# A change to a kernel

A Trainium2 kernel in raw Bass. Each change is traced through the code before it is run; then its result is given, and at the end why.

## The inputs

The reference program's inputs, by name, type and shape:

~~~text
x: float32 [32, 64, 512]
ctx_4096: float32 [32, 64, 512]
g_xattn: float32 [1]
g_ffn: float32 [1]
L0_xattn_Wq: float32 [4096, 512]
L0_xattn_Wk: float32 [1024, 512]
L0_xattn_Wv: float32 [1024, 512]
L0_xattn_Wd: float32 [512, 4096]
L0_ffn_qweight: int32 [512, 384]
L0_ffn_weight_scale: float32 [512, 1]
L0_ffn_weight_zero_point: float32 [512, 1]
L0_ffn_bias: float32 [512]
~~~

## The kernel

This version passes the check below. Parts that the changes do not touch are left out, as marked.

~~~python
from contextlib import ExitStack
import concourse.bass as bass
# ... lines 3 to 8 stand in the diff
AX = mybir.AxisListType
P = 128
B, S, D = 32, 64, 512
HEADS, GROUPS, DK = 32, 8, 128
HPG = HEADS // GROUPS
KC = D // P
TOKENS = B * S
BT = 512
BLOCKS = TOKENS // BT
TILES = BT // P
BPB = BT // S
PAIRS = HPG // 2
HI, LO = 0, 1
# ... lines 22 to 39 stand in the diff
        def sb(name, shape, dt=F32):
            return stack.enter_context(nc.sbuf_tensor(name, shape, dt))
        def bank(name):
            return stack.enter_context(nc.psum_tensor(name, [P, BT], F32))
        def sem(name):
            return stack.enter_context(nc.semaphore(name))
        xacc = sb("xacc", [P, BLOCKS * TILES, D])
        xT = sb("xT", [P, 2, KC, TOKENS], F16)
        cT = sb("cT", [P, 2, KC, TOKENS], F16)
        raw_q = sb("raw_q", [P, HPG, KC, DK])
        raw_k = sb("raw_k", [P, KC, DK])
        raw_v = sb("raw_v", [P, KC, DK])
        raw_d = sb("raw_d", [P, HPG, D])
        wq = sb("wq", [P, 2, HPG, KC, DK], F16)
        wk = sb("wk", [P, 2, KC, DK], F16)
        wv = sb("wv", [P, 2, KC, DK], F16)
# ... lines 56 to 65 left out
        c_raw = shared[:, :].rearrange("p (s n) -> p s n", s=2)
# ... lines 67 to 74 left out
        ident = sb("ident", [P, P], F16)
# ... lines 76 to 78 left out
        row_inv = sb("row_inv", [P, PAIRS, BPB])
# ... lines 80 to 110 stand in the diff
        av = [bank("av0"), bank("av1")]
        ps = bank("ps")
        pp = bank("pp")
        x0_ld = [sem(f"x0_ld{i}") for i in range(TILES)]
        x_ld = [sem(f"x_ld{i}") for i in range(BLOCKS)]
        c_ld = [sem(f"c_ld{i}") for i in range(BLOCKS)]
        g_ld = sem("g_ld")
        wq0_ld = [sem(f"wq0_ld{i}") for i in range(HPG)]
        wq_ld = sem("wq_ld")
        wkv_ld = sem("wkv_ld")
        wd_ld = sem("wd_ld")
# ... lines 122 to 124 left out
        const_0 = sem("const_0")
# ... lines 126 to 138 stand in the diff
        f_ok = sem("f_ok")
        wq_hi, wq_lo = sem("wq_hi"), sem("wq_lo")
# ... lines 141 to 155 stand in the diff
        k_mm, k_hi, k_lo = sem("k_mm"), sem("k_hi"), sem("k_lo")
# ... lines 157 to 174 left out
        def wait(eng, s, count):
            if not isinstance(count, int) or count > 0:
                eng.wait_ge(s, count)
# ... lines 178 to 185 left out
        def following(g, tb):
# ... lines 187 to 192 stand in the diff
            return (BLOCKS + tb - 1) * TILES if last and tb > 0 else None
        def ffn_bank(t):
            return (py if t < TILES else pa)[t % 2]
        def toks(tb):
            return slice(tb * BT, (tb + 1) * BT)
        block = stack.enter_context(nc.Block())
        @block.sync
        def _(sp):
            def load_x(tb):
# ... lines 202 to 209 stand in the diff
                             wqT[g].rearrange("p (h k n) -> p h k n", h=HPG, k=KC)).then_inc(wq_ld, 16)
            def load_kv(g):
                sp.dma_start(raw_k[:, :, :], wkT[g].rearrange("p (k n) -> p k n", k=KC)).then_inc(wkv_ld, 16)
                sp.dma_start(raw_v[:, :, :], wvT[g].rearrange("p (k n) -> p k n", k=KC)).then_inc(wkv_ld, 16)
            def load_d(g):
                sp.dma_start(raw_d[:, :, :], wdT[g].rearrange("p (h n) -> p h n", h=HPG)).then_inc(wd_ld, 16)
            def duplicate_v(m, par):
                sp.wait_ge(v_hi, m + 1)
                sp.wait_ge(v_lo, m + 1)
                for half in range(2):
                    for src in range(2):
                        sp.dma_start(v_dup[half * S:(half + 1) * S, par, src::2, :, :],
                                     v_nat[src * S:(src + 1) * S, :, :, :]).then_inc(v_dup_ld[par], 16)
            for t in range(TILES):
                sp.dma_start(xacc[:, t, :], x[t]).then_inc(x0_ld[t], 16)
# ... lines 225 to 237 stand in the diff
            duplicate_v(0, 0)
            load_ctx(3)
            def step(g, tb, first, last):
                _, tbm, m = following(g, tb)
                if not last and tb == 0:
# ... lines 243 to 246 left out
                    sp.wait_ge(wv_hi, g + 1)
                    sp.wait_ge(wv_lo, g + 1)
                    load_q(g + 1)
                    load_kv(g + 1)
                    sp.wait_ge(wd_hi, 4 * (g + 1))
# ... lines 252 to 259 stand in the diff
                    sp.dma_start(ff_rows[:, BIAS_ROW, :], bias.partition_broadcast(P)).then_inc(ff_ld, 16)
                if not (last and tb == BLOCKS - 1):
                    duplicate_v(m, tbm % 2)
# ... lines 263 to 269 left out
            groups(sp, step)
            for tb in range(BLOCKS):
                store(tb)
            sp.wait_ge(stored, 16 * BLOCKS * TILES)
        @block.gpsimd
# ... lines 275 to 281 stand in the diff
                pool.wait_ge(const_ok, half + 1)
# ... lines 283 to 300 stand in the diff
                pool.wait_ge(x_hi, t + 1)
                pool.tensor_tensor(xh[:, t % SLOTS, LO, :], xn[:, t % SLOTS, :], xh[:, t % SLOTS, HI, :],
# ... lines 303 to 309 stand in the diff
                    ins.then_inc(rs_ok, 1)
                    pool.wait_ge(rs_ok, count)
                for i in range(3):
                    y = rs[:, i, :]
                    chained(pool.tensor_tensor(rs_t[:, :], y, y, ALU.mult))
                    chained(pool.tensor_tensor(rs_t[:, :], rs_t[:, :], half_var[:, :], ALU.mult))
                    chained(pool.tensor_scalar(rs_t[:, :], rs_t[:, :], 1.5, 1.0 if i < 2 else XN_SCALE,
                                               ALU.add, ALU.mult))
                    chained(pool.tensor_tensor(rs[:, i + 1, :] if i < 2 else rstd[:, :], rs_t[:, :], y, ALU.mult))
            def residual(t):
# ... lines 320 to 322 left out
                pool.tensor_tensor(xacc[:, t, :], xacc[:, t, :], ff_rows[:, BIAS_ROW, :], ALU.add).then_inc(xb_ok, 1)
            def ffn_add(t):
                pool.wait_ge(xr_ok, t + 1)
# ... lines 326 to 358 stand in the diff
                        ffn_add(t)
                if ln is not None:
                    ln_rstd(ln // TILES)
                    if last and tb == BLOCKS - 1:
                        for t in range(TILES, 2 * TILES):
# ... lines 364 to 373 stand in the diff
                            ln_rstd(2 * BLOCKS - 1)
# ... lines 375 to 381 left out
        def _(act):
            def split_ctx(tb, chunks=range(KC)):
                if 0 in chunks:
                    act.wait_ge(c_ld[tb], 16)
                    act.wait_ge(c_mul_ok, tb + 1)
# ... lines 387 to 396 stand in the diff
                act.wait_ge(w_mul_ok, count)
                act.activation(wk[:, HI, :, :], raw_k[:, :, :], ACT.Copy, scale=w_mul[:, 1:2]).then_inc(wk_hi, 1)
            def split_wv(g):
                act.activation(wv[:, HI, :, :], raw_v[:, :, :], ACT.Copy, scale=w_mul[:, 2:3]).then_inc(wv_hi, 1)
# ... lines 401 to 404 left out
            def q_part(m, h):
                act.wait_ge(q_mm, 4 * m + h + 1)
                act.activation(q[:, HI, :, h, :], pa[h % 2][:, :].rearrange("p (b s) -> p b s", b=BPB), ACT.Copy,
                               scale=Q_SCALE).then_inc(q_hi, 1)
            def k_part(m):
                act.wait_ge(k_mm, m + 1)
                act.activation(k[:, HI, :], pa[0][:, :], ACT.Copy, scale=K_SCALE).then_inc(k_hi, 1)
            def v_part(m, par):
                act.wait_ge(v_mm, m + 1)
                wait(act, v_dup_ld[1 - par], 32 * (m + par))
                act.activation(v_nat[:, :, HI, :], pa[1][:, :].rearrange("p (t n) -> p t n", t=TILES), ACT.Copy,
                               scale=K_SCALE).then_inc(v_hi, 1)
# ... lines 417 to 437 left out
            def av_part(n, j):
                act.wait_ge(av_mm, 4 * n + j + 1)
                for bb in range(2):
                    at = (2 * j + bb) * S
                    last = act.activation(att[:, HI, :, at:at + S],
# ... lines 443 to 476 stand in the diff
                gm, tbm, m = following(g, tb)
                ahead = not (last and tb == BLOCKS - 1)
                reweigh = tb == 2 and not last
                ln = ln_tiles(tb, first, last)
# ... lines 481 to 503 left out
                if ahead:
                    k_part(m)
                p_transposed(n, 1)
                av_part(n, 0)
# ... lines 508 to 518 stand in the diff
                    ln_out(ln)
                    ln_hi(ln + SLOTS, last)
# ... lines 521 to 530 left out
            ln_hi(t0 + SLOTS, True)
            for t in range(1, TILES):
# ... lines 533 to 590 stand in the diff
                dve.tensor_scalar(f_y[:, cols], c_pow[:, cols], w_now[:, 1:2], tgy[:, 0:1],
                                  ALU.mult, ALU.mult).then_inc(f_ok, 1)
                dve.wait_ge(f_ok, count)
            def lo_part(out, in0, scale, hi, done):
                dve.scalar_tensor_tensor(out=out, in0=in0, scalar=scale, in1=hi,
                                         op0=ALU.mult, op1=ALU.subtract).then_inc(done, 1)
            def split_wq(g, h):
                dve.wait_ge(wq_hi, 4 * g + h + 1)
                lo_part(wq[:, LO, h, :, :], raw_q[:, h, :, :], w_mul[:, 0:1], wq[:, HI, h, :, :], wq_lo)
            def split_wk(g):
                dve.wait_ge(wk_hi, g + 1)
                lo_part(wk[:, LO, :, :], raw_k[:, :, :], w_mul[:, 1:2], wk[:, HI, :, :], wk_lo)
            def split_wv(g):
                dve.wait_ge(wv_hi, g + 1)
                lo_part(wv[:, LO, :, :], raw_v[:, :, :], w_mul[:, 2:3], wv[:, HI, :, :], wv_lo)
# ... lines 606 to 609 left out
            def q_part(m, h):
                dve.wait_ge(q_hi, 4 * m + h + 1)
                lo_part(q[:, LO, :, h, :], pa[h % 2][:, :].rearrange("p (b s) -> p b s", b=BPB), Q_SCALE,
                        q[:, HI, :, h, :], q_lo)
            def k_part(m):
                dve.wait_ge(k_hi, m + 1)
                lo_part(k[:, LO, :], pa[0][:, :], K_SCALE, k[:, HI, :], k_lo)
            def v_part(m):
                dve.wait_ge(v_hi, m + 1)
                lo_part(v_nat[:, :, LO, :], pa[1][:, :].rearrange("p (t n) -> p t n", t=TILES), K_SCALE,
                        v_nat[:, :, HI, :], v_lo)
# ... lines 621 to 644 left out
            def av_part(n, j):
                dve.wait_ge(av_hi, 4 * n + j + 1)
                for bb in range(2):
                    at = (2 * j + bb) * S
                    last = dve.scalar_tensor_tensor(
# ... lines 650 to 666 left out
            def ln_stats(tb, second):
                call = tb + (BLOCKS if second else 0)
# ... lines 669 to 672 left out
                dve.tensor_scalar(var_e[:, :], mv[:, :, 1], LN_EPS, None, ALU.add).then_inc(seed_ok, 1)
                dve.tensor_scalar(half_var[:, :], mv[:, :, 1], LN_EPS, -0.5, ALU.add, ALU.mult).then_inc(seed_ok, 1)
                dve.wait_ge(seed_ok, 4 * call + 2)
                dve.tensor_scalar(rs_bits[:, :], var_e[:, :].bitcast(I32), 1, None,
                                  ALU.logical_shift_right).then_inc(seed_ok, 1)
# ... lines 678 to 695 stand in the diff
                word, shift = ((0, 0), (0, 6), (1, 0), (2, 0))[j]
                dve.tensor_scalar(xn[:, j % 2, :].bitcast(I32), ff_raw[:, word, :], shift, 63,
                                  ALU.logical_shift_right, ALU.bitwise_and).then_inc(ffw_int, 1)
# ... lines 699 to 709 left out
            def ffn_zero(t):
                dve.wait_ge(xb_ok, t + 1)
                dve.wait_ge(x_hi, BLOCKS * TILES + t + 1)
                dve.scalar_tensor_tensor(out=xacc[:, t, :], in0=ff_rows[:, ZERO_ROW, :], scalar=x_sum[:, t:t + 1],
                                         in1=xacc[:, t, :], op0=ALU.mult, op1=ALU.add).then_inc(xr_ok, 1)
            def ffn_scaled(t):
                wait(dve, out_pool, t - len(xs) + 1)
# ... lines 717 to 725 stand in the diff
                dve.tensor_tensor(xacc[:, t, :], xacc[:, t, :], xs[t % len(xs)], ALU.add).then_inc(out_dve, 1)
# ... lines 727 to 774 stand in the diff
                ahead = not (last and tb == BLOCKS - 1)
                reweigh = tb == 2 and not last
                ln = ln_tiles(tb, first, last)
                final = last and tb == BLOCKS - 1
# ... lines 779 to 784 stand in the diff
                scores(n, tb, 0)
                if first and tb in (1, 2):
                    ctx_scale(tb + 1)
                if first and tb < 2:
# ... lines 789 to 792 left out
                    ffn_scaled(1)
# ... lines 794 to 799 stand in the diff
                if ahead:
                    q_part(m, 1)
# ... lines 802 to 804 left out
                    ffn_scaled(3)
# ... lines 806 to 820 stand in the diff
                    ffn_scaled(4)
# ... lines 822 to 837 left out
                for j in range(TILES):
# ... lines 839 to 843 left out
                    if ln is not None and j == 0:
                        for t in range(SLOTS):
# ... lines 846 to 859 stand in the diff
                            split_wq(g + 1, 2 * j + 1)
                        elif j == 2:
                            split_wk(g + 1)
                            split_wv(g + 1)
# ... lines 864 to 892 left out
        def _(pe):
# ... lines 894 to 902 left out
            def q_unit(gm, tbm, m, h, in_first):
                pe.wait_ge(wq_hi, 4 * gm + h + 1)
                pe.wait_ge(wq_lo, 4 * gm + h + 1)
                if h == 0:
                    if in_first:
                        pe.wait_ge(xT_ok, TILES * (tbm + 1))
                    wait(pe, k_hi, m)
                    wait(pe, k_lo, m)
                elif h == 1:
                    wait(pe, v_hi, m)
                    wait(pe, v_lo, m)
                else:
                    pe.wait_ge(q_hi, 4 * m + h - 1)
                    pe.wait_ge(q_lo, 4 * m + h - 1)
                product(pa[h % 2][:, :], lambda a, i: wq[:, a, h, i, :], lambda b, i: xT[:, b, i, toks(tbm)],
                        KC).then_inc(q_mm, 1)
            def k_unit(gm, tbm, m, in_first):
                pe.wait_ge(wk_hi, gm + 1)
                pe.wait_ge(wk_lo, gm + 1)
                pe.wait_ge(q_hi, 4 * m + 3)
                pe.wait_ge(q_lo, 4 * m + 3)
# ... lines 924 to 930 stand in the diff
                if 0 in tiles:
                    pe.wait_ge(wv_hi, gm + 1)
# ... lines 933 to 941 left out
            def score_unit(n, p):
# ... lines 943 to 948 left out
                for b in range(BPB):
                    for a, c in PASSES:
                        last = pe.matmul(ps[:, b * S:(b + 1) * S],
                                         q[:, a, b, 2 * p:2 * p + 2, :].rearrange("p e s -> p (e s)"),
# ... lines 953 to 962 stand in the diff
                                        pr[:, p, b, :, :].rearrange("p c s -> p (c s)"), ident[:, :])
                last.then_inc(pT_mm, 1)
# ... lines 965 to 977 left out
            def y_unit(g, n, j):
# ... lines 979 to 983 left out
                wait(pe, y_ok, 4 * n + j - 1)
                product(py[j % 2][:, :], lambda a, h: att[:, a, h, j * P:(j + 1) * P],
# ... lines 986 to 992 stand in the diff
                bank16 = av[t % 2][:, :].bitcast(F16)
                for c in (HI, LO):
                    for i in range(KC):
                        if t < BLOCKS * TILES:
                            part = xh[:, t % SLOTS, c, i * P:(i + 1) * P]
                        else:
                            part = xh[:, t % SLOTS, c, :].rearrange("p (i j) -> p j i", j=KC)[:, i, :]
# ... lines 1000 to 1002 left out
            def ffn_unit(t, n):
# ... lines 1004 to 1013 left out
                if t not in (TILES, TILES + 1):
                    wait(pe, f_scaled, t - 1)
                for i in range(KC):
                    for a in (HI, LO):
# ... lines 1018 to 1034 stand in the diff
                ahead = not (last and tb == BLOCKS - 1)
# ... lines 1036 to 1041 stand in the diff
                    ffn_unit(1, n)
# ... lines 1043 to 1048 stand in the diff
                if final:
# ... lines 1050 to 1052 left out
                if ahead:
# ... lines 1054 to 1060 stand in the diff
                    k_unit(gm, tbm, m, in_first)
                p_transpose(n, 1)
# ... lines 1063 to 1129 left out
~~~

## The check

Each version is built for the chip and then run in the instruction-level simulator with its race detector on. The run must end, and the outputs must be finite and agree with the reference within bounds. A version can fail by a data race, a semaphore race, a deadlock, NaN or inf, wrong values, a read of memory that it has not written, or a refusal by the build. The simulator fills memory that was never written with NaN and refuses most reads of bytes that still belong to an earlier tile.

## Change 1, to the kernel above

~~~diff
--- before.py
+++ after.py
@@ -3,6 +3,7 @@
 from concourse import mybir
 F32 = mybir.dt.float32
 F16 = mybir.dt.float16
+BF16 = mybir.dt.bfloat16
 I32 = mybir.dt.int32
 ALU = mybir.AluOpType
 ACT = mybir.ActivationFunctionType
@@ -22,18 +23,21 @@
 PASSES = ((HI, HI), (HI, LO), (LO, HI))
 SLOTS = 3
 FFN_POOL_TILES = BLOCKS * TILES - 3
-WARM_UP = 16
+DVE_LO = (2, 3, 28, 29, 30, 31)
+C0_DVE = (2, 3)
+WARM_UP = (4, 8)
 LN_EPS = 1e-5
 XN_SCALE = 2.0 ** 8
-W_SCALE = 2.0 ** 12
-Q_SCALE = 2.0 ** -15
-K_SCALE = 2.0 ** -20
+W_BOUND = 2.0 ** 15
+Q_SCALE = 2.0 ** -12
+K_SCALE = 2.0 ** -15
 P_SCALE = 2.0 ** 10
 AV_SCALE = 2.0 ** -10
-SCORE_UNSCALE = 1.0 / (XN_SCALE * W_SCALE * Q_SCALE * W_SCALE * W_SCALE * K_SCALE) * DK ** -0.5
-Y_UNSCALE = 1.0 / (W_SCALE * W_SCALE * K_SCALE * W_SCALE)
+SCORE_UNSCALE = 1.0 / (XN_SCALE * W_BOUND * Q_SCALE * W_BOUND * W_BOUND * K_SCALE) * DK ** -0.5
+Y_UNSCALE = 1.0 / (W_BOUND * W_BOUND * K_SCALE * W_BOUND)
 MASKED = -3.0e38
-EXPONENT = 0x7F800000
+BOUND_BITS = float(65 << 23)
+FACTOR_BITS = float(204 << 23)
 RSQRT_MAGIC = 0x5F3759DF
 def build(nc, x, ctxT, wqT, wkT, wvT, wdT, g_x, g_f, qw, w_scale, w_zero, bias, out):
     with ExitStack() as stack:
@@ -80,31 +84,30 @@
         gates = sb("gates", [P, 2])
         tg = sb("tg", [P, 2])
         tgy = sb("tgy", [P, 1])
-        head_max = sb("head_max", [P, HPG])
-        w_max = sb("w_max", [P, 4])
-        w_all = sb("w_all", [P, 4])
-        w_grd = sb("w_grd", [P, 4])
-        w_pow = sb("w_pow", [P, 4])
-        w_inv = sb("w_inv", [P, 4])
-        w_mul = sb("w_mul", [P, 4])
+        ones = sb("ones", [P, 1])
+        junk = sb("junk", [P, 2 * D], BF16)
+        w_ss = sb("w_ss", [P, 6])
+        w_exp = sb("w_exp", [P, 4], I32)
+        w_two = sb("w_two", [P, 2, 4])
+        w_pow, w_mul = w_two[:, 0, :], w_two[:, 1, :]
         w_prod = sb("w_prod", [P, 2])
         w_now = sb("w_now", [P, 2])
         f_score = sb("f_score", [P, BLOCKS])
         f_y = sb("f_y", [P, BLOCKS])
-        c_max = sb("c_max", [P, BLOCKS])
-        c_all = sb("c_all", [P, BLOCKS])
-        c_grd = sb("c_grd", [P, BLOCKS])
-        c_pow = sb("c_pow", [P, BLOCKS])
-        c_inv = sb("c_inv", [P, BLOCKS])
-        c_mul = sb("c_mul", [P, BLOCKS])
+        c_ss = sb("c_ss", [P, 2 * BLOCKS])
+        c_exp = sb("c_exp", [P, BLOCKS], I32)
+        c_two = sb("c_two", [P, 2, BLOCKS])
+        c_pow, c_mul = c_two[:, 0, :], c_two[:, 1, :]
         bn = sb("bn", [P, TILES, 6])
         mv = sb("mv", [P, TILES, 2])
-        var_e = sb("var_e", [P, TILES])
-        half_var = sb("half_var", [P, TILES])
+        ln_small = sb("ln_small", [P, 5, TILES])
+        var_e = ln_small[:, 0, :]
+        half_var = ln_small[:, 1, :]
         rs_bits = sb("rs_bits", [P, TILES], I32)
         rs = sb("rs", [P, 3, TILES])
-        rs_t = sb("rs_t", [P, TILES])
-        rstd = sb("rstd", [P, TILES])
+        rs_t = ln_small[:, 2, :]
+        rs_u = ln_small[:, 3, :]
+        rstd = ln_small[:, 4, :]
         x_sum = sb("x_sum", [P, BLOCKS * TILES])
         pa = [bank("pa0"), bank("pa1")]
         py = [bank("py0"), bank("py1")]
@@ -126,13 +129,10 @@
         const_ok = sem("const_ok")
         tanh_ok = sem("tanh_ok")
         tgy_ok = sem("tgy_ok")
-        head_max_ok = sem("head_max_ok")
-        w_max_ok = sem("w_max_ok")
-        w_max_seen = sem("w_max_seen")
-        w_red_ok = sem("w_red_ok")
-        w_grd_ok = sem("w_grd_ok")
+        w_ss_ok = sem("w_ss_ok")
+        w_nm = sem("w_nm")
+        w_exp_ok = sem("w_exp_ok")
         w_pow_ok = sem("w_pow_ok")
-        w_inv_ok = sem("w_inv_ok")
         w_mul_ok = sem("w_mul_ok")
         w_prod_ok = sem("w_prod_ok")
         w_now_ok = sem("w_now_ok")
@@ -141,15 +141,15 @@
         wk_hi, wk_lo = sem("wk_hi"), sem("wk_lo")
         wv_hi, wv_lo = sem("wv_hi"), sem("wv_lo")
         wd_hi, wd_lo = sem("wd_hi"), sem("wd_lo")
-        c_max_ok, c_red_ok, c_grd_ok, c_pow_ok, c_inv_ok, c_mul_ok = [
-            sem(s) for s in ("c_max_ok", "c_red_ok", "c_grd_ok", "c_pow_ok", "c_inv_ok", "c_mul_ok")]
-        c_hi, c_scaled, c_lo = sem("c_hi"), sem("c_scaled"), sem("c_lo")
+        c_ss_ok, c_nm, c_exp_ok, c_pow_ok, c_mul_ok = [
+            sem(s) for s in ("c_ss_ok", "c_nm", "c_exp_ok", "c_pow_ok", "c_mul_ok")]
+        c_hi, c_scaled, c_lo, c0_lo = sem("c_hi"), sem("c_scaled"), sem("c_lo"), sem("c0_lo")
         bn_ok = sem("bn_ok")
         mv_ok = sem("mv_ok")
         seed_ok = sem("seed_ok")
-        rs_ok = sem("rs_ok")
+        rs_ok, rs0_ok = sem("rs_ok"), sem("rs0_ok")
         xn_ok = sem("xn_ok")
-        x_hi, x_lo = sem("x_hi"), sem("x_lo")
+        x_hi, x_lo, xd_lo = sem("x_hi"), sem("x_lo"), sem("xd_lo")
         xT_mm = sem("xT_mm")
         xT_ok = sem("xT_ok")
         q_mm, q_hi, q_lo = sem("q_mm"), sem("q_hi"), sem("q_lo")
@@ -187,6 +187,15 @@
             return (g, tb + 1, 4 * g + tb + 1) if tb + 1 < BLOCKS else (g + 1, 0, 4 * g + BLOCKS)
         def scales(g):
             return g + 3
+        def squares(g):
+            return 6 * (g + 1)
+        def wait_x_lo(eng, t):
+            if t in DVE_LO:
+                eng.wait_ge(xd_lo, DVE_LO.index(t) + 1)
+            elif t >= 0:
+                eng.wait_ge(x_lo, t + 1 - sum(u < t for u in DVE_LO))
+        def c_pool(tb, kc):
+            return KC * tb + kc + 1 - (len(C0_DVE) if tb > 0 else 0)
         def ln_tiles(tb, first, last):
             if first and tb < 2:
                 return (tb + 2) * TILES
@@ -202,8 +211,10 @@
                 sp.dma_start(xacc[:, tb * TILES:(tb + 1) * TILES, :],
                              x[tb * TILES:(tb + 1) * TILES].rearrange("t p d -> p t d")).then_inc(x_ld[tb], 16)
             def load_ctx(tb):
-                wait(sp, c_scaled, KC * (tb - 1))
-                wait(sp, c_lo, KC * (tb - 1))
+                if tb > 1:
+                    sp.wait_ge(c_hi, KC * (tb - 1))
+                    sp.wait_ge(c_lo, c_pool(tb - 2, KC - 1 - (len(C0_DVE) if tb == 2 else 0)))
+                    sp.wait_ge(c0_lo, len(C0_DVE))
                 sp.dma_start(c_raw[:, tb % 2, :], ctxT[tb]).then_inc(c_ld[tb], 16)
             def load_q(g):
                 sp.dma_start(raw_q[:, :, :, :],
@@ -225,13 +236,13 @@
             for h in range(HPG):
                 sp.dma_start(raw_q[:, h, :, :],
                              wqT[0][:, h * D:(h + 1) * D].rearrange("p (k n) -> p k n", k=KC)).then_inc(wq0_ld[h], 16)
-            load_x(1)
             load_ctx(0)
             load_kv(0)
+            load_x(1)
+            load_ctx(1)
             load_d(0)
             sp.dma_start(gates[:, 0:1], g_x.partition_broadcast(P)).then_inc(g_ld, 16)
             sp.dma_start(gates[:, 1:2], g_f.partition_broadcast(P)).then_inc(g_ld, 16)
-            load_ctx(1)
             load_x(2)
             load_x(3)
             load_ctx(2)
@@ -252,8 +263,8 @@
                     sp.wait_ge(wd_lo, 4 * (g + 1))
                     load_d(g + 1)
                 if last and tb == 0:
-                    sp.wait_ge(c_scaled, KC * BLOCKS)
-                    sp.wait_ge(c_lo, KC * BLOCKS)
+                    sp.wait_ge(c_hi, KC * BLOCKS)
+                    sp.wait_ge(c_lo, c_pool(BLOCKS - 1, KC - 1))
                     sp.dma_start(ff_raw, qw.rearrange("c p n -> p c n")).then_inc(ff_ld, 16)
                     sp.dma_start(ff_rows[:, ZERO_ROW, :], w_zero.partition_broadcast(P)).then_inc(ff_ld, 16)
                     sp.dma_start(ff_rows[:, SCALE_ROW, :], w_scale.partition_broadcast(P)).then_inc(ff_ld, 16)
@@ -275,7 +286,8 @@
         def _(pool):
             pool.memset(ident[:, :], 0.0).then_inc(const_0, 1)
             pool.memset(mask[:, :, :], 0.0).then_inc(const_0, 1)
-            pool.wait_ge(const_0, 2)
+            pool.memset(ones[:, :], 1.0).then_inc(const_0, 1)
+            pool.wait_ge(const_0, 3)
             pool.affine_select(out=ident[:, :], in_=ident[:, :], compare_op=ALU.not_equal, fill=1.0, base=0,
                                pattern=[[-1, P]], channel_multiplier=1).then_inc(const_ok, 1)
             for half in range(2):
@@ -283,18 +295,9 @@
                 rows = mask[half * S:(half + 1) * S, 0, :]
                 pool.affine_select(out=rows, in_=rows, compare_op=ALU.is_ge, fill=MASKED, base=0,
                                    pattern=[[-1, S]], channel_multiplier=1).then_inc(const_ok, 1)
-            def reduce_ctx(tb):
-                pool.wait_ge(c_max_ok, tb + 1)
-                pool.partition_all_reduce(c_all[:, tb:tb + 1], c_max[:, tb:tb + 1], P,
-                                          bass.bass_isa.ReduceOp.max).then_inc(c_red_ok, 1)
-            def reduce_w(maxima, cols):
-                pool.wait_ge(w_max_ok, maxima)
-                pool.sem_inc(w_max_seen, 1)
-                pool.partition_all_reduce(w_all[:, cols], w_max[:, cols], P,
-                                          bass.bass_isa.ReduceOp.max).then_inc(w_red_ok, 1)
             def ctx_lo(tb, chunks=range(KC)):
                 for kc in chunks:
-                    pool.wait_ge(c_scaled, KC * tb + kc + 1)
+                    pool.wait_ge(c_scaled, c_pool(tb, kc))
                     pool.tensor_tensor(cT[:, LO, kc, toks(tb)], c_raw[:, tb % 2, kc * BT:(kc + 1) * BT],
                                        cT[:, HI, kc, toks(tb)], ALU.subtract).then_inc(c_lo, 1)
             def ln_lo(t):
@@ -303,7 +306,7 @@
                                    ALU.subtract).then_inc(x_lo, 1)
             def ln_rstd(call):
                 pool.wait_ge(seed_ok, 4 * (call + 1))
-                count = 12 * call
+                count = 12 * (call - 1)
                 def chained(ins):
                     nonlocal count
                     count += 1
@@ -326,33 +329,16 @@
                 pool.wait_ge(f_scaled, t + 1)
                 pool.tensor_tensor(xacc[:, t, :], xacc[:, t, :], xs[t % len(xs)], ALU.add).then_inc(out_pool, 1)
             pool.wait_ge(const_ok, 3)
-            ln_rstd(0)
-            reduce_w(1, slice(0, 1))
-            pool.wait_ge(w_red_ok, 1)
             for t in range(2):
                 ln_lo(t)
-            pool.wait_ge(x_lo, TILES)
-            reduce_ctx(0)
-            pool.wait_ge(c_red_ok, 1)
-            reduce_w(3, slice(1, 3))
-            pool.wait_ge(w_red_ok, 2)
-            ctx_lo(0)
+            ctx_lo(0, range(KC - len(C0_DVE)))
             ln_rstd(1)
-            pool.wait_ge(c_lo, KC)
-            reduce_ctx(1)
-            pool.wait_ge(c_red_ok, 2)
             for t in range(TILES):
                 ln_lo(TILES + t)
-            pool.wait_ge(x_lo, 2 * TILES)
-            reduce_w(4, slice(3, 4))
-            pool.wait_ge(w_red_ok, 3)
             ctx_lo(1)
             def step(g, tb, first, last):
                 ln = ln_tiles(tb, first, last)
                 if first and tb in (1, 2):
-                    pool.wait_ge(x_lo, (tb + 2) * TILES)
-                    reduce_ctx(tb + 1)
-                    pool.wait_ge(c_red_ok, tb + 2)
                     ctx_lo(tb + 1)
                 if last and tb == BLOCKS - 1:
                     for t in range(TILES):
@@ -364,10 +350,6 @@
                             ffn_add(t)
                     for t in range(TILES):
                         ln_lo(ln + t)
-                if not last and tb == 1:
-                    if first:
-                        pool.wait_ge(x_lo, BLOCKS * TILES)
-                    reduce_w(4 * (g + 2), slice(0, 4))
                 if last and tb > 0:
                     for t in range((tb - 1) * TILES, tb * TILES):
                         if t == (BLOCKS - 1) * TILES - 2:
@@ -387,10 +369,41 @@
                 for kc in chunks:
                     part = c_raw[:, tb % 2, kc * BT:(kc + 1) * BT]
                     act.activation(cT[:, HI, kc, toks(tb)], part, ACT.Copy, scale=c_mul[:, tb:tb + 1]).then_inc(c_hi, 1)
+                    if tb == 0 and kc in C0_DVE:
+                        continue
                     act.activation(part, part, ACT.Copy, scale=c_mul[:, tb:tb + 1]).then_inc(c_scaled, 1)
+            def ctx_squares(tb, w_before):
+                act.wait_ge(c_ld[tb], 16)
+                for half in range(2):
+                    if half == 0:
+                        act.wait_ge(w_ss_ok, w_before)
+                    else:
+                        act.wait_ge(c_ss_ok, 2 * tb + 1)
+                    act.activation(junk[:, :], c_raw[:, tb % 2, half * 2 * D:(half + 1) * 2 * D], ACT.Square,
+                                   accum_out=c_ss[:, 2 * tb + half:2 * tb + half + 1]).then_inc(c_ss_ok, 1)
+            def squares_q(g, half):
+                if half == 0 and (not isinstance(g, int) or g > 0):
+                    act.wait_ge(wq_ld, 16 * g)
+                wait(act, w_ss_ok, 6 * g + half)
+                act.activation(junk[:, :], raw_q[:, 2 * half:2 * half + 2, :, :].rearrange("p h k n -> p (h k n)"),
+                               ACT.Square, accum_out=w_ss[:, half:half + 1]).then_inc(w_ss_ok, 1)
+            def squares_kv(g, c_before=0):
+                act.wait_ge(wkv_ld, 32 * (g + 1))
+                wait(act, c_ss_ok, c_before)
+                for i, raw in enumerate((raw_k, raw_v)):
+                    act.wait_ge(w_ss_ok, 6 * g + 2 + i)
+                    act.activation(junk[:, 0:D], raw[:, :, :].rearrange("p k n -> p (k n)"),
+                                   ACT.Square, accum_out=w_ss[:, 2 + i:3 + i]).then_inc(w_ss_ok, 1)
+            def squares_d(g, c_before=0):
+                act.wait_ge(wd_ld, 16 * (g + 1))
+                wait(act, c_ss_ok, c_before)
+                for half in range(2):
+                    act.wait_ge(w_ss_ok, 6 * g + 4 + half)
+                    act.activation(junk[:, :], raw_d[:, 2 * half:2 * half + 2, :].rearrange("p h n -> p (h n)"),
+                                   ACT.Square, accum_out=w_ss[:, 4 + half:5 + half]).then_inc(w_ss_ok, 1)
             def split_wq(g, h):
                 if h == 0:
-                    act.wait_ge(w_mul_ok, scales(g) if not isinstance(g, int) or g > 0 else 1)
+                    act.wait_ge(w_mul_ok, scales(g))
                 act.activation(wq[:, HI, h, :, :], raw_q[:, h, :, :], ACT.Copy,
                                scale=w_mul[:, 0:1]).then_inc(wq_hi, 1)
             def split_wk(g, count):
@@ -443,34 +456,37 @@
                                           av[j % 2][:, bb * 256:(bb + 1) * 256].rearrange("p (h s) -> p h s", h=HPG),
                                           ACT.Copy, scale=AV_SCALE)
                 last.then_inc(av_hi, 1)
+            for half in range(2):
+                for h in (2 * half, 2 * half + 1):
+                    act.wait_ge(wq0_ld[h], 16)
+                squares_q(0, half)
             for t in range(SLOTS):
                 ln_hi(t, False)
             ln_out(0)
             ln_hi(SLOTS, False)
             for t in range(1, TILES):
                 ln_out(t)
-            act.wait_ge(wq_hi, 2)
-            for h in range(2, HPG):
-                split_wq(0, h)
+            ctx_squares(0, 2)
+            act.wait_ge(g_ld, 32)
+            act.activation(tg[:, :], gates[:, :], ACT.Tanh).then_inc(tanh_ok, 1)
             q_part(0, 0)
+            squares_kv(0, 2)
+            q_part(0, 1)
             split_ctx(0, (0, 1))
-            q_part(0, 1)
-            split_wk(0, 2)
-            split_wv(0)
             q_part(0, 2)
             split_ctx(0, (2, 3))
             q_part(0, 3)
-            k_part(0)
             for t in range(SLOTS):
                 ln_hi(TILES + t, False)
+            k_part(0)
+            ctx_squares(1, 4)
             v_part(0, 0)
+            squares_d(0, 4)
             ln_out(TILES)
             ln_hi(TILES + SLOTS, False)
             ln_out(TILES + 1)
             ln_out(TILES + 2)
             ln_out(TILES + 3)
-            act.wait_ge(g_ld, 32)
-            act.activation(tg[:, :], gates[:, :], ACT.Tanh).then_inc(tanh_ok, 1)
             split_ctx(1)
             def step(g, tb, first, last):
                 n = 4 * g + tb
@@ -508,11 +524,20 @@
                 av_part(n, 1)
                 if ahead:
                     v_part(m, tbm % 2)
+                if tb == 1 and not last:
+                    squares_q(g + 1, 0)
                 av_part(n, 2)
                 if reweigh:
                     for h in range(HPG):
                         split_wq(g + 1, h)
+                if tb == 1 and not last:
+                    squares_q(g + 1, 1)
                 av_part(n, 3)
+                if first and tb < 2:
+                    ctx_squares(tb + 2, 6 + 2 * tb)
+                if tb == 1 and not last:
+                    squares_kv(g + 1, 2 * BLOCKS if first else 0)
+                    squares_d(g + 1)
                 if ln is not None:
                     for t in range(SLOTS):
                         ln_hi(ln + t, last)
@@ -533,58 +558,37 @@
                 ln_out(t0 + t)
         @block.vector
         def _(dve):
-            def power_of_two(raw, guarded, pow2, inverse, factor, cols, red_ok, grd_ok, pow_ok, inv_ok_, mul_ok, count):
-                dve.wait_ge(red_ok, count)
-                dve.tensor_scalar(guarded[:, cols], raw[:, cols], 1e-30, None, ALU.max).then_inc(grd_ok, 1)
-                dve.wait_ge(grd_ok, count)
-                dve.tensor_scalar(pow2[:, cols].bitcast(I32), guarded[:, cols].bitcast(I32), EXPONENT, None,
-                                  ALU.bitwise_and).then_inc(pow_ok, 1)
-                dve.wait_ge(pow_ok, count)
-                dve.reciprocal(inverse[:, cols], pow2[:, cols]).then_inc(inv_ok_, 1)
-                dve.wait_ge(inv_ok_, count)
-                dve.tensor_scalar(factor[:, cols], inverse[:, cols], W_SCALE, None, ALU.mult).then_inc(mul_ok, 1)
-            def ctx_max(tb):
-                dve.wait_ge(c_ld[tb], 16)
-                dve.tensor_reduce(c_max[:, tb:tb + 1], c_raw[:, tb % 2, :], AX.X, ALU.max,
-                                  apply_absolute_value=True).then_inc(c_max_ok, 1)
+            def powers_of_two(norms, exps, pow2, factor, cols, nm, exp_done, pow_done, mul_done, count):
+                dve.wait_ge(nm, count)
+                dve.tensor_scalar(exps[:, cols], norms.bitcast(I32), 24, 23, ALU.logical_shift_right,
+                                  ALU.logical_shift_left).then_inc(exp_done, 1)
+                dve.wait_ge(exp_done, count)
+                dve.tensor_scalar(factor[:, cols].bitcast(I32), exps[:, cols], -1.0, FACTOR_BITS,
+                                  ALU.mult, ALU.add).then_inc(mul_done, 1)
+                dve.tensor_scalar(pow2[:, cols].bitcast(I32), exps[:, cols], BOUND_BITS, None,
+                                  ALU.add).then_inc(pow_done, 1)
             def ctx_scale(tb):
-                power_of_two(c_all, c_grd, c_pow, c_inv, c_mul, slice(tb, tb + 1),
-                             c_red_ok, c_grd_ok, c_pow_ok, c_inv_ok, c_mul_ok, tb + 1)
-            def weight_max(g, which):
-                if 0 in which:
-                    dve.wait_ge(wq_ld, 16 * g)
-                if 1 in which:
-                    dve.wait_ge(wkv_ld, 32 * (g + 1))
-                for i, raw in enumerate((raw_q[:, :, :, :].rearrange("p h k n -> p (h k n)"),
-                                         raw_k[:, :, :].rearrange("p k n -> p (k n)"),
-                                         raw_v[:, :, :].rearrange("p k n -> p (k n)"),
-                                         raw_d[:, :, :].rearrange("p h n -> p (h n)"))):
-                    if i not in which:
-                        continue
-                    if i == 3:
-                        dve.wait_ge(wd_ld, 16 * (g + 1))
-                    dve.tensor_reduce(w_max[:, i:i + 1], raw, AX.X, ALU.max,
-                                      apply_absolute_value=True).then_inc(w_max_ok, 1)
-            def first_wq_max():
-                for h in range(HPG):
-                    dve.wait_ge(wq0_ld[h], 16)
-                    dve.tensor_reduce(head_max[:, h:h + 1], raw_q[:, h, :, :].rearrange("p k n -> p (k n)"), AX.X,
-                                      ALU.max, apply_absolute_value=True).then_inc(head_max_ok, 1)
-                dve.wait_ge(head_max_ok, HPG)
-                dve.tensor_reduce(w_max[:, 0:1], head_max[:, :], AX.X, ALU.max).then_inc(w_max_ok, 1)
-            def weight_scale(g, cols, count):
-                power_of_two(w_all, w_grd, w_pow, w_inv, w_mul, cols,
-                             w_red_ok, w_grd_ok, w_pow_ok, w_inv_ok, w_mul_ok, count)
+                powers_of_two(pp[:, 4:5], c_exp, c_pow, c_mul, slice(tb, tb + 1),
+                              c_nm, c_exp_ok, c_pow_ok, c_mul_ok, tb + 1)
+            def weight_scale(cols, count):
+                powers_of_two(pp[:, cols], w_exp, w_pow, w_mul, cols,
+                              w_nm, w_exp_ok, w_pow_ok, w_mul_ok, count)
+            def ctx_lo(tb, chunks):
+                for kc in chunks:
+                    dve.wait_ge(c_hi, KC * tb + kc + 1)
+                    lo_part(cT[:, LO, kc, toks(tb)], c_raw[:, tb % 2, kc * BT:(kc + 1) * BT], c_mul[:, tb:tb + 1],
+                            cT[:, HI, kc, toks(tb)], c0_lo)
             def weight_products(g, count):
+                dve.wait_ge(w_pow_ok, count)
                 for i in range(2):
                     dve.tensor_tensor(w_prod[:, i:i + 1], w_pow[:, 2 * i:2 * i + 1], w_pow[:, 2 * i + 1:2 * i + 2],
                                       ALU.mult).then_inc(w_prod_ok, 1)
-                dve.wait_ge(w_mul_ok, count)
             def unscale(g, cols, count):
                 if cols.start == 0:
                     dve.wait_ge(w_prod_ok, 2 * (g + 1))
                     dve.tensor_copy(w_now[:, :], w_prod[:, :]).then_inc(w_now_ok, 1)
                     dve.wait_ge(w_now_ok, g + 1)
+                dve.wait_ge(c_pow_ok, cols.stop)
                 dve.tensor_scalar(f_score[:, cols], c_pow[:, cols], w_now[:, 0:1], SCORE_UNSCALE,
                                   ALU.mult, ALU.mult).then_inc(f_ok, 1)
                 wait(dve, y_ok, 16 * g)
@@ -678,18 +682,35 @@
                 dve.wait_ge(seed_ok, 4 * call + 3)
                 dve.tensor_scalar(rs[:, 0, :].bitcast(I32), rs_bits[:, :], -1.0, float(RSQRT_MAGIC),
                                   ALU.mult, ALU.add).then_inc(seed_ok, 1)
+            def first_rstd():
+                dve.wait_ge(seed_ok, 4)
+                count = 0
+                def chained(ins):
+                    nonlocal count
+                    count += 1
+                    ins.then_inc(rs0_ok, 1)
+                    dve.wait_ge(rs0_ok, count)
+                for i in range(3):
+                    y = rs[:, i, :]
+                    chained(dve.tensor_tensor(rs_t[:, :], y, half_var[:, :], ALU.mult))
+                    chained(dve.tensor_tensor(rs_u[:, :], rs_t[:, :], y, ALU.mult))
+                    if i < 2:
+                        chained(dve.scalar_tensor_tensor(out=rs[:, i + 1, :], in0=rs_u[:, :], scalar=1.5, in1=y,
+                                                         op0=ALU.add, op1=ALU.mult))
+                chained(dve.tensor_scalar(rs_u[:, :], rs_u[:, :], 1.5, XN_SCALE, ALU.add, ALU.mult))
+                chained(dve.tensor_tensor(rstd[:, :], rs_u[:, :], rs[:, 2, :], ALU.mult))
             def ln_norm(t):
-                dve.wait_ge(rs_ok, 12 * (t // TILES + 1))
-                wait(dve, x_lo, t - SLOTS + 1)
+                if t >= TILES:
+                    dve.wait_ge(rs_ok, 12 * (t // TILES))
+                wait_x_lo(dve, t - SLOTS)
                 at = t % TILES
                 dve.tensor_scalar(xn[:, t % SLOTS, :], xacc[:, t % (BLOCKS * TILES), :], mv[:, at, 0:1],
                                   rstd[:, at:at + 1], ALU.subtract, ALU.mult).then_inc(xn_ok, 1)
             def ln_lo(t):
                 dve.wait_ge(x_hi, t + 1)
-                dve.wait_ge(x_lo, t)
                 dve.wait_ge(xn_ok, t + 1)
                 dve.tensor_tensor(xh[:, t % SLOTS, LO, :], xn[:, t % SLOTS, :], xh[:, t % SLOTS, HI, :],
-                                  ALU.subtract).then_inc(x_lo, 1)
+                                  ALU.subtract).then_inc(xd_lo, 1)
             def ffn_weight(j):
                 if j == 0:
                     dve.wait_ge(ff_ld, 64)
@@ -717,9 +738,8 @@
                 dve.wait_ge(f_mm, t + 1)
                 dve.tensor_tensor(xs[t % len(xs)], ffn_bank(t)[:, :], ff_rows[:, SCALE_ROW, :],
                                   ALU.mult).then_inc(f_scaled, 1)
-            def wq_high(h):
-                dve.tensor_scalar(wq[:, HI, h, :, :], raw_q[:, h, :, :], w_mul[:, 0:1], None,
-                                  ALU.mult).then_inc(wq_hi, 1)
+            def high(out, raw, col, done):
+                dve.tensor_scalar(out, raw, w_mul[:, col:col + 1], None, ALU.mult).then_inc(done, 1)
             def ffn_result(t):
                 dve.wait_ge(xr_ok, t + 1)
                 dve.wait_ge(f_scaled, t + 1)
@@ -727,48 +747,45 @@
             for t in range(TILES):
                 ln_bn(0, t, False)
             ln_stats(0, False)
-            first_wq_max()
+            first_rstd()
             for t in range(SLOTS):
                 ln_norm(t)
-            weight_scale(0, slice(0, 1), 1)
+            weight_scale(slice(0, 1), 1)
             dve.wait_ge(w_mul_ok, 1)
-            wq_high(0)
+            high(wq[:, HI, 0, :, :], raw_q[:, 0, :, :], 0, wq_hi)
+            ln_lo(2)
             ln_norm(SLOTS)
-            wq_high(1)
-            ln_lo(2)
+            split_wq(0, 0)
             ln_lo(3)
-            split_wq(0, 0)
-            split_wq(0, 1)
-            ctx_max(0)
-            split_wq(0, 2)
-            ctx_scale(0)
-            weight_max(0, (1, 2))
-            q_part(0, 0)
-            split_wq(0, 3)
-            weight_scale(0, slice(1, 3), 2)
-            q_part(0, 1)
+            for h in range(1, HPG):
+                high(wq[:, HI, h, :, :], raw_q[:, h, :, :], 0, wq_hi)
+                split_wq(0, h)
             for t in range(2):
                 ln_bn(1, t, False)
+            ctx_scale(0)
+            q_part(0, 0)
+            weight_scale(slice(1, 3), 2)
+            dve.wait_ge(w_mul_ok, 2)
+            high(wk[:, HI, :, :], raw_k[:, :, :], 1, wk_hi)
             split_wk(0)
-            q_part(0, 2)
+            q_part(0, 1)
             for t in range(2, TILES):
                 ln_bn(1, t, False)
             ln_stats(1, False)
+            high(wv[:, HI, :, :], raw_v[:, :, :], 2, wv_hi)
             split_wv(0)
-            q_part(0, 3)
-            ctx_max(1)
-            k_part(0)
-            for t in range(SLOTS):
-                ln_norm(TILES + t)
-            ctx_scale(1)
-            v_part(0)
-            ln_norm(TILES + SLOTS)
-            weight_max(0, (3,))
-            weight_scale(0, slice(3, 4), 3)
-            weight_products(0, 3)
+            q_part(0, 2)
+            ctx_lo(0, C0_DVE)
             dve.wait_ge(tanh_ok, 1)
             dve.tensor_scalar(tgy[:, :], tg[:, 0:1], Y_UNSCALE, None, ALU.mult).then_inc(tgy_ok, 1)
             dve.wait_ge(tgy_ok, 1)
+            for t in range(SLOTS):
+                ln_norm(TILES + t)
+            q_part(0, 3)
+            k_part(0)
+            ln_norm(TILES + SLOTS)
+            ctx_scale(1)
+            v_part(0)
             def step(g, tb, first, last):
                 n = 4 * g + tb
                 gm, tbm, m = following(g, tb)
@@ -779,6 +796,8 @@
                 if first:
                     if tb == 0:
                         dve.wait_ge(const_ok, 3)
+                        weight_scale(slice(3, 4), 3)
+                        weight_products(0, 3)
                     unscale(g, slice(tb, tb + 1), 2 * (tb + 1))
                 elif tb == 0:
                     unscale(g, slice(0, BLOCKS), 2 * BLOCKS + 2 * g)
@@ -794,6 +813,9 @@
                 if ahead:
                     q_part(m, 0)
                 scores(n, tb, 1)
+                if reweigh:
+                    weight_scale(slice(0, 4), scales(g + 1))
+                    weight_products(g + 1, scales(g + 1))
                 normalise(n, 0)
                 if final:
                     ffn_scaled(2)
@@ -806,15 +828,10 @@
                 if ahead:
                     q_part(m, 2)
                 p_part(n, 1)
-                if reweigh:
-                    weight_scale(g + 1, slice(0, 4), scales(g + 1))
-                    weight_products(g + 1, scales(g + 1))
                 if ahead:
                     q_part(m, 3)
                 if tb == 0:
                     split_wd(g)
-                if first and tb == 1:
-                    ctx_max(3)
                 if ahead:
                     k_part(m)
                 if final:
@@ -846,14 +863,10 @@
                             ln_norm(ln + t)
                     if ln is not None and j == 1:
                         ln_norm(ln + SLOTS)
-                    if first and tb == 0 and j == 2:
-                        ctx_max(2)
                     if last and tb == 0:
                         ffn_weight(j)
                     if last and tb == 2:
                         ffn_zero(j)
-                    if tb == 1 and not last:
-                        weight_max(g + 1, ((0,), (1, 2), (3,), ())[j])
                     if reweigh:
                         if j < 2:
                             split_wq(g + 1, 2 * j)
@@ -924,7 +937,10 @@
                 def chunk(i):
                     if in_first:
                         pe.wait_ge(c_hi, KC * tbm + i + 1)
-                        pe.wait_ge(c_lo, KC * tbm + i + 1)
+                        if tbm == 0 and i in C0_DVE:
+                            pe.wait_ge(c0_lo, C0_DVE.index(i) + 1)
+                        else:
+                            pe.wait_ge(c_lo, c_pool(tbm, i))
                 product(pa[0][:, :], lambda a, i: wk[:, a, i, :], lambda b, i: cT[:, b, i, toks(tbm)],
                         KC, chunk).then_inc(k_mm, 1)
             def v_unit(gm, tbm, m, tiles):
@@ -953,10 +969,12 @@
                                          k[:, c, b * S:(b + 1) * S],
                                          start=((a, c) == PASSES[0]), stop=((a, c) == PASSES[-1]))
                 last.then_inc(s_mm, 1)
-            def p_transpose(n, p):
+            def p_transpose(n, p, norms=0, ctx_norms=0):
                 pe.wait_ge(p_hi, 2 * n + p + 1)
                 pe.wait_ge(p_lo, 2 * n + p + 1)
                 wait(pe, pT_ok, 2 * n + p)
+                wait(pe, w_exp_ok, norms)
+                wait(pe, c_exp_ok, ctx_norms)
                 bank16 = pp[:, :].bitcast(F16)
                 for b in range(BPB):
                     last = pe.transpose(bank16[:, b * P:(b + 1) * P],
@@ -986,7 +1004,7 @@
                         lambda b, h: wd[:, b, h, :], HPG).then_inc(y_mm, 1)
             def ln_transpose(t, av_before):
                 pe.wait_ge(x_hi, t + 1)
-                pe.wait_ge(x_lo, t + 1)
+                wait_x_lo(pe, t)
                 wait(pe, xT_ok, t - 1)
                 wait(pe, av_hi, av_before)
                 wait(pe, av_lo, av_before)
@@ -1018,17 +1036,41 @@
                         last = pe.matmul(ffn_bank(t)[:, :], xT[:, a, i, t * P:(t + 1) * P], ff_w[:, i, :],
                                          start=(i == 0 and a == HI), stop=(i == KC - 1 and a == LO))
                 last.then_inc(f_mm, 1)
+            def norm_sum(col, parts):
+                for i, part in enumerate(parts):
+                    last = pe.matmul(pp[:, col:col + 1], ones[:, :].to_broadcast([P, P]), part, start=(i == 0), stop=(i == len(parts) - 1))
+                return last
+            def ctx_norm(tb, w_before):
+                pe.wait_ge(c_ss_ok, 2 * tb + 2)
+                pe.wait_ge(w_exp_ok, w_before)
+                norm_sum(4, [c_ss[:, 2 * tb + i:2 * tb + i + 1] for i in range(2)]).then_inc(c_nm, 1)
+            def weight_norms(cols, ready, c_before=0):
+                pe.wait_ge(w_ss_ok, ready)
+                wait(pe, c_exp_ok, c_before)
+                for col in cols:
+                    last = norm_sum(col, [w_ss[:, i:i + 1] for i in ((0, 1), (2,), (3,), (4, 5))[col]])
+                last.then_inc(w_nm, 1)
+            def warm_up(count):
+                for _ in range(count):
+                    pe.matmul(pp[:, :], ident[:, :], ident[:, :].unsqueeze(1).to_broadcast([P, BT // P, P]),
+                              start=True, stop=True)
             pe.wait_ge(const_ok, 1)
             pe.wait_ge(seed_ok, 4)
-            for _ in range(WARM_UP):
-                pe.matmul(pp[:, :], ident[:, :], ident[:, :].unsqueeze(1).to_broadcast([P, BT // P, P]),
-                          start=True, stop=True)
+            warm_up(WARM_UP[0])
+            weight_norms((0,), 2)
+            pe.wait_ge(w_exp_ok, 1)
+            warm_up(WARM_UP[1])
             for t in range(TILES):
                 ln_transpose(t, 0)
-            for h in range(HPG):
+            q_unit(0, 0, 0, 0, True)
+            ctx_norm(0, 1)
+            q_unit(0, 0, 0, 1, True)
+            weight_norms((1, 2), 4, 1)
+            for h in range(2, HPG):
                 q_unit(0, 0, 0, h, True)
             k_unit(0, 0, 0, True)
             v_unit(0, 0, 0, range(TILES))
+            ctx_norm(1, 2)
             def step(g, tb, first, last):
                 n = 4 * g + tb
                 gm, tbm, m = following(g, tb)
@@ -1036,6 +1078,8 @@
                 in_first = first and tbm > 0
                 ln = ln_tiles(tb, first, last)
                 final = last and tb == BLOCKS - 1
+                if first and tb == 0:
+                    weight_norms((3,), squares(0), 2)
                 score_unit(n, 0)
                 if final:
                     ffn_unit(0, n)
@@ -1043,6 +1087,10 @@
                 if first and tb == 0:
                     for t in range(TILES, 2 * TILES):
                         ln_transpose(t, 0)
+                if first and tb in (1, 2):
+                    ctx_norm(tb + 1, 3)
+                if tb == 2 and not last:
+                    weight_norms(range(4), squares(g + 1), BLOCKS if first else 0)
                 if ahead:
                     q_unit(gm, tbm, m, 0, in_first)
                 score_unit(n, 1)
@@ -1054,7 +1102,12 @@
                     q_unit(gm, tbm, m, 1, in_first)
                     q_unit(gm, tbm, m, 2, in_first)
                     q_unit(gm, tbm, m, 3, in_first)
-                p_transpose(n, 0)
+                if first and tb == 0:
+                    p_transpose(n, 0, 3)
+                elif tb == 2 and not last:
+                    p_transpose(n, 0, scales(g + 1))
+                else:
+                    p_transpose(n, 0, 0, tb + 2 if first and tb == 1 else 0)
                 if final:
                     ffn_unit(5, n)
                 if ahead:
~~~

### Trace

1. The hunks, in order.
- Constants: BF16, `DVE_LO`, `C0_DVE`, `WARM_UP` as a pair, `W_BOUND`, new scales and bit constants.
- Tiles: max/guard/inverse tiles go; `ones`, `junk`, `w_ss`, `w_exp`, `w_two`, `c_ss`, `c_exp`, `c_two`, `ln_small` arrive.
- Semaphores: `w_ss_ok`, `w_nm`, `w_exp_ok`, `c_ss_ok`, `c_nm`, `c_exp_ok`, `c0_lo`, `rs0_ok`, `xd_lo`.
- Helpers: `squares`, `wait_x_lo`, `c_pool`.
- SP: load order, and waits before `c_raw` is reused.
- Pool: all reduces go, `ones` memset, `ln_rstd(0)` goes, new counts.
- ACT: squares into `junk`, their sums into `w_ss` and `c_ss`; the first weight splits leave.
- DVE: `powers_of_two` from PSUM `pp`, `first_rstd`, `ctx_lo`, `high`, new order.
- PE: norm matmuls into `pp` columns 0 to 4, waits in `p_transpose`.

2. The arithmetic. The norm word's biased exponent E gives h = E>>1 by `24, 23`, left as h<<23. `pow2` is (h+65)<<23 and `factor` is (204-h)<<23. For E = 128 the sum lies in [2,4), E = 129 gives [4,8); h = 64, pow2 = 2^2, factor = 2^13, product 2^15 = `W_BOUND`. The norm is below 2.83, so no scaled element passes 0.71·2^15, under fp16's limit. Both adds work on multiples of 2^23, exact in fp32; 204<<23 is under 2^31. The unscale constants hold the same three `W_BOUND` factors with the new scales. The lower scaled rms (about 32 for a spread matrix) still leaves the lo parts precise.

3. Is `ones` written before PE reads it? `pool.wait_ge(const_0, 3)` precedes the first affine_select, whose `const_ok` PE awaits. The stationary is fp32 SBUF broadcast, the moving `[P,1]` fp32, the output one fp32 PSUM column. Each column's first matmul has start; the bank-wide bit clear hurts no other column, since no accumulation stays open across columns.

4. Can PE write bank `pp` while DVE reads a norm? The Trainium skill's PSUM page makes any same-bank access of two engines a collision. First `weight_norms((0,), 2)`, then `pe.wait_ge(w_exp_ok, 1)` before the second warm-up. `ctx_norm(0, 1)` waits w_exp 1; `weight_norms((1,2),4,1)` waits c_exp 1; `ctx_norm(1,2)` waits w_exp 2; `weight_norms((3,),6,2)` waits c_exp 2; `p_transpose(0,0,3)` waits w_exp 3. At tb=1, `ctx_norm(2,3)` is followed by `p_transpose` with c_exp 3. At tb=2, `ctx_norm(3,3)`, then norms waiting c_exp 4, then w_exp 4 = scales(1). The exps instruction alone reads the norms in `pp`, and its increment is the one awaited. Every link is paired.

5. Is `pp` free of the previous step's `pT` when norms are written at tb=1 or 2? PE has by then issued that step's attention products, which consume the evacuated pT; their waits are in left-out lines, so nothing printed shows a fault.

6. `junk` on ACT. w_ss goes 1,2 (q); `ctx_squares(0,2)` waits 2, then c_ss 1, reaching 2; kv waits c_ss 2, w_ss 2 and 3; `ctx_squares(1,4)` waits w_ss 4, then c_ss 3; d waits c_ss 4, w_ss 4 and 5. `ctx_squares(2,6)` waits 6. Then `squares_q(1,0)` waits wq_ld 16 and w_ss 6, though the last writer raised c_ss to 6. Is that write unordered? `squares_q` follows `v_part(m)`, which waits `v_mm`; PE raised that after `ctx_norm(2,3)` waited c_ss 6. The order exists transitively. `ctx_squares(3,8)` follows both q halves, kv waits c_ss 8, d follows kv.

7. Removed load waits. DVE now reads `raw_q` without `wq0_ld`. ACT waits each `wq0_ld[h]`, the squares raise w_ss, PE waits it, w_nm reaches DVE. The same chain carries wkv_ld and wd_ld. `c_raw` reaches through c_ld, c_ss, c_nm.

8. `c_raw` reuse. `load_ctx(2)` waits c_hi 4, c_lo c_pool(0,1)=2, c0_lo 2: all readers of slot 0. `load_ctx(3)` waits c_hi 8, c_lo c_pool(1,3)=6 (Pool gives 2+4). The last wait is 14, the total Pool makes. `c_scaled` skips chunks 2 and 3 of block 0, so DVE sees raw data, and Pool's (1,0) waits 3, the third increment. DVE's pointer scalar `c_mul` is its own write with no direct wait; `c_hi` 3 lies behind ACT's `c_mul_ok` 1. `k_unit` waits c_lo 1, 2 and c0_lo 1, 2.

9. x_lo counts. Pool does 0, 1, 4…27, DVE 2, 3, 28…31. `wait_x_lo(4)` = 5-2 = 3, Pool's third; t=27 gives 26; t=31 gives xd 6. `ln_norm(5)` waits tile 2, xd 1. Any wait inside the left-out `ln_hi` cannot be checked.

10. rstd. `first_rstd` computes y(1.5 - v·y²/2), with each RAW waited on rs0_ok; `rs` indices reach 2. Pool call k starts at 12(k-1), ends 12k, which `ln_norm` awaits for t//4 = k. Does Pool's call 1 overwrite `rstd` under `ln_norm(3)`? DVE's `ln_lo(3)` waited xn_ok 4 before seeding call 1. It does not.

11. Deadlock in the prologue. DVE's `weight_scale(0:1)` needs w_nm 1, ACT squares only. PE then transposes; tile 2 needs DVE `ln_lo(2)`, placed after `high`, waiting only x_hi 3. Tile 3 needs ACT `ln_hi(3)` after `ln_out(0)`, needing Pool's tile 0: free. `q_unit` 0, `ctx_norm(0)` need `ctx_squares(0)`, before ACT's first q_part. `weight_norms((1,2))` needs kv squares, after ACT `q_part(0,0)`, and c_exp 1, before DVE's `q_part(0,0)`. `ctx_lo` on DVE needs c_hi 4 after q_mm 3, free. `ln_norm(7)` needs Pool tile 4, hence `ln_hi(4)`, whose xn came before DVE's `q_part(0,3)`. `ctx_scale(1)` needs `ctx_norm(1)` after `v_unit`, and ACT's squares stand before its `v_part`. No cycle.

12. Steps. At tb=2, DVE's early `weight_scale(0:4, 4)` needs w_nm 4 and thus w_ss 12, made by ACT at the end of tb=1; wd_ld 32 comes from `load_d(1)`, gated on split_wd in tb=0. Rewriting `w_prod` at tb=2 follows w_now's copy, awaited by w_now_ok. `w_mul` column 3's old readers finished with wd at tb=0. `weight_products` waits w_pow_ok; `unscale` waits c_pow_ok cols.stop, 1 to 4.

13. Legality. Square on ACT reads fp32 SBUF, writes bf16 `junk`, accumulates to fp32. DVE reads one PSUM operand as int32 and writes SBUF. `junk` adds 2 KiB per partition; the total cannot be formed.

14. Weighing: every suspicion traced closes on a printed line or rests on unseen ones without contrary evidence. The riskiest new access is the DVE read of `pp` beside PE writes, closed by `wait(pe, w_exp_ok, norms)` and its companions. The forecast is that the check is passed.

Verdict before the run: it passes the check (chance of passing: 77 in 100).

### Result

The version passed the check. It also gave the right result on a Trainium2 chip.

## Why change 1 passed

A near version failed with a data race:

~~~text
PsumBankConflict: PSUM bank conflict (core 0): PE WRITE(pp) and the earlier DVE READ(pp) both use PSUM bank 7, partitions 0-31, and nothing orders them: the earlier instruction is DVE instruction #42 and engine PE is only synchronized with DVE instructions through #35.
Prior Instruction I-1542 : DVE TensorScalarPtr wait:S[c_nm]>=1 out=[dt.int32@c_exp_set:[[4, 128], [1, 1]]] in=[dt.int32@pp_set+4:[[512, 128], [1, 1]], 24, 23] op0=AluOpType.logical_shift_right reverse0=False op1=AluOpType.logical_shift_left reverse1=False apply_transpose=False is_tensor_scalar_addr=False is_scalar_tensor_tensor=False is_tensor_tensor_scan=False negate_second_output=False  update:S[c_exp_ok]++1
[cut]
~~~

From that version to this one (the hunks that bear on the fault; 8 others are left out):

~~~diff
--- before.py
+++ after.py
@@ -1041,9 +1041,11 @@
                     last = pe.matmul(pp[:, col:col + 1], ones[:, :].to_broadcast([P, P]), part, start=(i == 0), stop=(i == len(parts) - 1))
                 return last
-            def ctx_norm(tb):
+            def ctx_norm(tb, w_before):
                 pe.wait_ge(c_ss_ok, 2 * tb + 2)
+                pe.wait_ge(w_exp_ok, w_before)
                 norm_sum(4, [c_ss[:, 2 * tb + i:2 * tb + i + 1] for i in range(2)]).then_inc(c_nm, 1)
-            def weight_norms(cols, ready):
+            def weight_norms(cols, ready, c_before=0):
                 pe.wait_ge(w_ss_ok, ready)
+                wait(pe, c_exp_ok, c_before)
                 for col in cols:
                     last = norm_sum(col, [w_ss[:, i:i + 1] for i in ((0, 1), (2,), (3,), (4, 5))[col]])
@@ -1062,12 +1064,12 @@
                 ln_transpose(t, 0)
             q_unit(0, 0, 0, 0, True)
-            ctx_norm(0)
+            ctx_norm(0, 1)
             q_unit(0, 0, 0, 1, True)
-            weight_norms((1, 2), 4)
+            weight_norms((1, 2), 4, 1)
             for h in range(2, HPG):
                 q_unit(0, 0, 0, h, True)
             k_unit(0, 0, 0, True)
             v_unit(0, 0, 0, range(TILES))
-            ctx_norm(1)
+            ctx_norm(1, 2)
             def step(g, tb, first, last):
                 n = 4 * g + tb
~~~

The easiest place to break is PSUM bank `pp`. PE writes norm columns there while DVE reads earlier ones in `powers_of_two`. The rule comes from the message and the PSUM page of the Trainium skill: PE and DVE must not meet in one bank and quadrant, whatever the columns.

In the prologue `ctx_norm(0, 1)` writes column 4, and DVE reads it in `ctx_scale(0)`. PE's next norms come from `weight_norms((1, 2), 4, 1)`, whose `wait(pe, c_exp_ok, c_before)` holds them until that read has raised `c_exp_ok` to 1.

The near version called `weight_norms((1, 2), 4)` with no such wait. Its message names the DVE read: `wait:S[c_nm]>=1`, output `c_exp_set`, update `c_exp_ok`. Its printed part does not name the PE instruction; in the printed order this norm write is PE's first write to `pp` after `ctx_norm(0)`, whose result that read awaited. If `split_wq(0, 1)` is #35, which `q_unit` for head 1 awaits through `wq_lo`, then two `high`, two `split_wq` and two `ln_bn` at one instruction each (that body is left out) put the read at #42, as printed.

`ctx_norm`'s `pe.wait_ge(w_exp_ok, w_before)` guards the opposite turn; the near version lacks it too, but its message concerns the other turn, so the run shown does not test its absence alone. The exps instruction is the only norm reader of `pp`, so its increment suffices.

The trace in hindsight. Step 4 decided it, with the right pairs of waits.

False words:
- Step 2, "about 32": for `wq` the lower norm is √2·2^13, about 11585, over 262144 elements, giving an rms near 22.6.
- Step 4, "any same-bank access of two engines": the skill's rule is bank and quadrant, at the same time; here all quadrants are shared.
- Step 11, "waiting only x_hi 3": `ln_lo(2)` also waits `xn_ok` 3, already issued earlier on DVE.
- Step 11, "ACT squares only": PE raises `w_nm` only after its waits on `const_ok` 1 and `seed_ok` 4 as well; DVE seeds earlier, so no cycle follows.
- Step 11, "`q_unit` 0, `ctx_norm(0)` need `ctx_squares(0)`": only `ctx_norm(0)` does; `q_unit` for head 0 waits on `wq_hi`, `wq_lo` and `xT_ok`.

Step 5 rested on left-out lines, as did part of step 9 (`ln_hi`) and the space total in step 13. The pass settles these for the simulator; the chip result, reported separately, was also right.

To carry over. When several small matmul results share one PSUM bank and quadrant and another engine reads them, check that each later PE write there is ordered after the last read, as by a wait on the semaphore which that read raised, even when the columns differ.
